# A change to a kernel

A Trainium2 kernel in raw Bass. Each change is traced through the code before it is run; then its result is given, and at the end why.

## The inputs

From the reference program:

~~~python
kernel_name = 'mk_pixart_seq_d2_seqx_r4_7b0447'
~~~

The reference program's inputs, by name, type and shape:

~~~text
x: float32 [8, 112, 256]
ctx_1024: float32 [8, 375, 256]
cond_1024: float32 [8, 256]
L0_xcond_Wq: float32 [256, 256]
L0_xcond_bq: float32 [256]
L0_xcond_Wkv: float32 [256, 512]
L0_xcond_bkv: float32 [512]
L0_xcond_Wp: float32 [256, 256]
L0_xcond_bp: float32 [256]
L0_xcond_Wss_q: float32 [256, 512]
L0_xcond_bss_q: float32 [512]
L0_xcond_Wss_kv: float32 [256, 512]
L0_xcond_bss_kv: float32 [512]
L1_xcond_ada_w: float32 [256, 1536]
L1_xcond_ada_b: float32 [1536]
L1_xcond_qkv_w: float32 [256, 768]
L1_xcond_qkv_b: float32 [768]
L1_xcond_self_o_w: float32 [256, 256]
L1_xcond_self_o_b: float32 [256]
L1_xcond_norm2_g: float32 [256]
L1_xcond_norm2_b: float32 [256]
L1_xcond_q_w: float32 [256, 256]
L1_xcond_q_b: float32 [256]
L1_xcond_kv_w: float32 [256, 512]
L1_xcond_kv_b: float32 [512]
L1_xcond_cross_o_w: float32 [256, 256]
L1_xcond_cross_o_b: float32 [256]
L1_xcond_mlp_w1: float32 [256, 1024]
L1_xcond_mlp_b1: float32 [1024]
L1_xcond_mlp_w2: float32 [1024, 256]
L1_xcond_mlp_b2: float32 [256]
~~~

## The kernel

This version passes the check below. Parts that the changes do not touch are left out, as marked.

~~~python
from contextlib import ExitStack
import numpy as np
import concourse.bass as bass
from concourse import mybir
F32 = mybir.dt.float32
BF16 = mybir.dt.bfloat16
ALU = mybir.AluOpType
ACT = mybir.ActivationFunctionType
AX_X = mybir.AxisListType.X
P = 128
B, T, L, C = 8, 112, 375, 256
H, D = 16, 16
CH = C // P
HC = P // D
HID = 4 * C
KEYS = [min(P, L - k) for k in range(0, L, P)]
NT = len(KEYS)
PAIRS = B // 2
SCALE = float(D) ** -0.5
TERMS_K = [0, 1, 0, 1, 2, 0]
TERMS_Q = [0, 0, 1, 1, 0, 2]
NTERM = len(TERMS_K)
WIDE = B * T + P - T
QUAD = 4
DEEP = NTERM * D
AUG = DEEP + 3
MODS = [("q_scale", 1.0), ("q_bias", 0.0), ("kv_scale", 1.0), ("kv_bias", 0.0),
        ("shift_msa", 0.0), ("scale_msa", 1.0), ("shift_mlp", 0.0), ("scale_mlp", 1.0)]
def wait(eng, sem, count):
    if isinstance(count, int) and count <= 0:
        return
    eng.wait_ge(sem, count)
def wait_all(eng, pairs):
    for sem, count in pairs:
        eng.wait_ge(sem, count)
class Parts:
    def __init__(self, tensor, vector, scalar, gpsimd, sync, **more):
        self.tensor, self.vector, self.scalar, self.gpsimd, self.sync = tensor, vector, scalar, gpsimd, sync
        self.more = more
class Room:
    def __init__(self, space):
        self.space, self.at = space, 0
    def take(self, shape, dt=F32):
        words = int(np.prod(shape[1:])) * (2 if dt == BF16 else 4) // 4
        view = self.space[0:shape[0], self.at:self.at + words]
        self.at += words
        if dt == BF16:
            view = view.bitcast(BF16)
        names = "abcd"[:len(shape) - 1]
        if len(names) == 1:
            return view
        return view.rearrange(f"p ({' '.join(names)}) -> p {' '.join(names)}", **dict(zip(names[1:], shape[2:])))
class Semaphores:
    def __init__(self, nc):
        self.nc, self.all = nc, []
    def new(self, name):
        self.all.append(self.nc.alloc_semaphore(name))
        return self.all[-1]
    def __enter__(self):
        return self
    def __exit__(self, *_):
        self.nc.clear_and_free_semaphores(self.all)
        self.nc.all_engine_barrier()
class Shared:
    pass
def allocate(nc, ctx, dram):
    sh = Shared()
    def sb(name, shape, dt=F32):
        return ctx.enter_context(nc.sbuf_tensor(name, shape, dt))
    sh.dram = dram
    sh.bank = [ctx.enter_context(nc.psum_tensor(f"bank{i}", [P, 512], F32)) for i in range(8)]
    sh.ident = sb("ident", [P, P])
    sh.ident_bf = sb("ident_bf", [P, P], BF16)
    sh.x = sb("x_tokens", [T, B, C])
    sh.ctx = sb("ctx_tokens", [P, B, NT, C])
    sh.ctx_mean = sb("ctx_mean", [P, B, NT])
    sh.ctx_rstd = sb("ctx_rstd", [P, B, NT])
    sh.zero = sb("zero", [P, L])
    sh.silu_t = sb("silu_t", [P, CH, B])
    sh.mod = sb("mod", [P, len(MODS), CH, B])
    gates = [sb(f"gate{g}", [P, B * C]) for g in range(2)]
    sh.gate_space = gates
    sh.gate = [g[0:T, :].rearrange("t (b c) -> t b c", c=C) for g in gates]
    sh.wq0 = sb("wq0", [P, CH, C])
    sh.wkv0 = sb("wkv0", [P, CH, 2 * C])
    sh.wo0 = sb("wo0", [P, CH, C])
    sh.wqkv1 = sb("wqkv1", [P, CH, 3 * C])
    sh.wo1 = sb("wo1", [P, CH, C])
    sh.wq2 = sb("wq2", [P, CH, C])
    sh.wkv2 = sb("wkv2", [P, CH, 2 * C])
    sh.wo2 = sb("wo2", [P, CH, C])
    sh.bcol = sb("bias_columns", [P, 9, CH])
    sh.bhid = sb("bias_hidden", [P, HID // P])
    sh.brow = sb("bias_rows", [P, 7, C])
    sh.q_all = sb("q_stack_all", [AUG, H, WIDE], BF16)
    k_space = sb("k_stack_all", [P, H, WIDE], BF16)
    sh.k_all = k_space[0:AUG]
    mod_w = k_space[:, :, :].rearrange("p h n -> p (h n)").bitcast(F32)
    sh.wss = mod_w[:, 0:CH * 4 * C].rearrange("p (k n) -> p k n", k=CH)
    sh.ctx_t = [mod_w[:, i * CH * L:(i + 1) * CH * L].rearrange("p (c n) -> p c n", c=CH) for i in range(4)]
    at = 4 * CH * L
    sh.w1 = mod_w[:, at:at + CH * HID].rearrange("p (k n) -> p k n", k=CH)
    sh.w2 = mod_w[:, at + CH * HID:at + 2 * CH * HID].rearrange("p (k n) -> p k n", n=C)
    sh.wada = mod_w[:, at:at + CH * 6 * C].rearrange("p (k n) -> p k n", k=CH)
    sh.v_space = sb("v_all", [P, B * H * (D + 1)])
    sh.v_all = sh.v_space[0:T, :].rearrange("t (b h e) -> t b h e", b=B, h=H)
    sh.k_space = sb("k_stack", [P, 2 * H * NT * P // 2])
    stack = Room(sh.k_space)
    sh.k_st = [stack.take([AUG, H, NT * P], BF16) for i in range(2)]
    sh.v_sb = [sb(f"v_tokens{i}", [P, NT, H, D + 1]) for i in range(2)]
    return sh
BIAS_COLS = ["bq0", "bk0", "bq1", "bk1", "g2", "b2", "bq2", "bk2", "spare"]
BIAS_ROWS = ["bv0", "bp0", "bv1", "bo1", "bv2", "bo2", "bmlp2"]
def load(nc, sh, ctx, sems, ins):
    def sb(name, shape, dt=F32):
        return ctx.enter_context(nc.sbuf_tensor(name, shape, dt))
# ... lines 117 to 122 left out
    cond_in, ctx_zero, zeroed, ident_set, half_set = (
        sems.new(n) for n in ("cond_in", "ctx_zero", "zeroed", "ident_set", "half_set"))
# ... lines 125 to 127 left out
    sh.mod_in = sems.new("mod_in")
    sh.x_in = sems.new("x_in")
    sh.wq_in = sems.new("wq_in")
    sh.ctx_in = sems.new("ctx_in")
    sh.w_in = sems.new("w_in")
    sh.late_in = sems.new("late_in")
    sh.mod_done = sems.new("mod_done")
    sh.ctx_stats_done = sems.new("ctx_stats_done")
    sh.consts_done = sems.new("consts_done")
    def chunks(w):
        return w.rearrange("(k p) n -> p k n", p=P)
    def col(v):
        return v.rearrange("(k p) -> p k", p=P)
# ... lines 141 to 169 left out
    def gpsimd(pool):
        pool.memset(sh.ident[:, :], 0.0).then_inc(zeroed, 1)
        pool.memset(sh.ident_bf[:, :], 0.0).then_inc(zeroed, 1)
        pool.wait_ge(zeroed, 2)
        for m in (sh.ident, sh.ident_bf):
            pool.affine_select(out=m[:, :], in_=m[:, :], compare_op=ALU.not_equal, fill=1.0,
                               base=0, pattern=[[-1, P]], channel_multiplier=1).then_inc(ident_set, 1)
        pool.memset(half[:, :, :], -0.5).then_inc(half_set, 1)
    def gpsimd_late(pool):
        for s in range(2):
            pool.memset(sh.v_sb[s][:, :, :, D:D + 1], 1.0).then_inc(sh.consts_done, 1)
        pool.memset(sh.zero[:, :], 0.0).then_inc(sh.consts_done, 1)
        pool.memset(sh.q_all[:, :, B * T:], 0.0).then_inc(sh.consts_done, 1)
        pool.wait_ge(half_set, 1)
        pool.wait_ge(veps_done, 1)
        pool.tensor_tensor(sh.ctx_rstd[:, :, :], veps[:, :, :], half[:, :, :], ALU.pow).then_inc(sh.ctx_stats_done, 1)
    def scalar(act):
        act.wait_ge(cond_in, 16)
        act.activation(e[:, :], cond[:, :], ACT.Exp, scale=-1.0).then_inc(exp_done, 1)
    def vector(dve):
        dve.memset(sh.ctx[96:P, :, NT - 1, :], 0.0).then_inc(ctx_zero, 1)
        dve.wait_ge(exp_done, 1)
        dve.tensor_scalar(den[:, :], e[:, :], 1.0, None, ALU.add).then_inc(silu_step, 1)
        dve.wait_ge(silu_step, 1)
        dve.reciprocal(sig[:, :], den[:, :]).then_inc(silu_step, 1)
        dve.wait_ge(silu_step, 2)
        dve.tensor_tensor(silu[:, :], cond[:, :], sig[:, :], ALU.mult).then_inc(silu_ready, 1)
        dve.wait_ge(silu_t_psum, 1)
        dve.tensor_copy(sh.silu_t[:, :, :], sh.bank[6][:, 0:CH * B].rearrange("p (k b) -> p k b", b=B)).then_inc(silu_t_ready, 1)
    def vector_mod(dve):
        dve.wait_ge(mod_psum, 1)
        mp = sh.bank[7][:, 0:4 * CH * B].rearrange("p (m k b) -> p m k b", k=CH, b=B)
        for m in range(4):
            for k in range(CH):
                dve.tensor_scalar(sh.mod[:, m, k, :], mp[:, m, k, :], bmod[:, m, k:k + 1], MODS[m][1], ALU.add, ALU.add).then_inc(sh.mod_done, 1)
    def vector_late(dve):
        dve.memset(sh.bank[4][:, :], 0.0).then_inc(sh.consts_done, 1)
        dve.wait_ge(sh.ctx_in, 16 * NT)
        for b in range(B):
# ... lines 209 to 214 left out
        dve.wait_ge(aggr_done, B * NT)
        dve.tensor_scalar(veps[:, :, :], mv[:, :, :, 1], 1e-5, None, ALU.add).then_inc(veps_done, 1)
        dve.tensor_copy(sh.ctx_mean[:, :, :], mv[:, :, :, 0]).then_inc(sh.ctx_stats_done, 1)
    def tensor(pe):
        pe.wait_ge(silu_ready, 1)
        pe.wait_ge(ident_set, 2)
        for k in range(CH):
            last = pe.transpose(sh.bank[6][:, k * B:(k + 1) * B], silu[:, k * P:(k + 1) * P], sh.ident[0:B, 0:B])
        last.then_inc(silu_t_psum, 1)
        pe.wait_ge(silu_t_ready, 1)
        pe.wait_ge(sh.mod_in, 16 * 6)
        for m in range(4):
            for k in range(CH):
                o = (m * CH + k) * B
                for kk in range(CH):
                    last = pe.matmul(sh.bank[7][:, o:o + B], sh.wss[:, kk, m * C + k * P:m * C + (k + 1) * P],
                                     sh.silu_t[:, kk, :], start=kk == 0, stop=kk == CH - 1)
        last.then_inc(mod_psum, 1)
    return Parts(tensor, vector, scalar, gpsimd, sync, gpsimd_late=gpsimd_late, vector_mod=vector_mod, vector_late=vector_late)
def modulate_second(nc, sh, ctx, sems, ins):
    def sb(name, shape, dt=F32):
        return ctx.enter_context(nc.sbuf_tensor(name, shape, dt))
# ... lines 237 to 241 left out
    sh.gate_in = sems.new("gate_in")
    sh.mod1_done = sems.new("mod1_done")
# ... lines 244 to 246 left out
    def sync(sp):
        with nc.allow_non_contiguous_dma(reason="biases, a few KB in all"):
            for m, at in enumerate(part_at):
                sp.dma_start(bmod[:, m, :], ada_b[at:at + C].rearrange("(k p) -> p k", p=P)).then_inc(bias_in, 16)
            for g, at in enumerate(gate_at):
                sp.dma_start(bgate[:, g, :], ada_b[at:at + C].partition_broadcast(B)).then_inc(bias_in, 16)
        sp.wait_ge(gates_ready, 2)
        sp.dma_start(sh.dram["gate"], gates[:, :, :]).then_inc(gate_dram, 16)
        sp.wait_ge(gate_dram, 16)
        for g in range(2):
            sp.dma_start(sh.gate[g], sh.dram["gate"][:, g, :].partition_broadcast(T)).then_inc(sh.gate_in, 16)
    def vector(dve):
        dve.wait_ge(bias_in, 16 * 6)
        dve.wait_ge(mod_psum, 1)
        mp = sh.bank[6][:, 0:4 * CH * B].rearrange("p (m k b) -> p m k b", k=CH, b=B)
        for m in range(4):
            for k in range(CH):
                dve.tensor_scalar(sh.mod[:, 4 + m, k, :], mp[:, m, k, :], bmod[:, m, k:k + 1], MODS[4 + m][1], ALU.add, ALU.add).then_inc(sh.mod1_done, 1)
        dve.wait_ge(gate_psum, 1)
        for g in range(2):
            dve.tensor_tensor(gates[:, g, :], sh.bank[7][0:B, g * C:(g + 1) * C], bgate[:, g, :], ALU.add).then_inc(gates_ready, 1)
    def tensor(pe):
        for m in range(4):
            for k in range(CH):
                o = (m * CH + k) * B
                for kk in range(CH):
                    last = pe.matmul(sh.bank[6][:, o:o + B], sh.wada[:, kk, part_at[m] + k * P:part_at[m] + (k + 1) * P],
                                     sh.silu_t[:, kk, :], start=kk == 0, stop=kk == CH - 1)
        last.then_inc(mod_psum, 1)
        for g in range(2):
            for kk in range(CH):
                last = pe.matmul(sh.bank[7][0:B, g * C:(g + 1) * C], sh.silu_t[:, kk, :],
                                 sh.wada[:, kk, gate_at[g]:gate_at[g] + C], start=kk == 0, stop=kk == CH - 1)
        last.then_inc(gate_psum, 1)
    return Parts(tensor, vector, None, None, sync, gate_psum=gate_psum, gates_ready=gates_ready)
def project(nc, sh, ctx, sems, name, eps, scale_of, bias_of, wq, bq, qkv, rooms, tensor_first=(), scalar_first=(), k_first=(), v_first=()):
    N4 = QUAD * T
    QUADS = B // QUAD
    def sb(n, shape, dt=F32):
        return ctx.enter_context(nc.sbuf_tensor(f"{name}_{n}", shape, dt))
    def sem(n):
        return sems.new(f"{name}_{n}")
    stats, mv = sb("stats", [T, B, 6]), sb("mv", [T, B, 2])
    veps, half, rstd = (sb(n, [T, B]) for n in ("veps", "half", "rstd"))
    def place(n, shape, dt=F32):
        room = rooms.get(n.split("_")[-1].rstrip("01"))
        return room.take(shape, dt) if room else sb(n, shape, dt)
    xn = place("xn", [T, B, C])
    xt = [place(f"xt{i}", [P, CH, N4]) for i in range(QUADS)]
    kinds = ["q", "k"] if qkv else ["q"]
    NK = len(kinds)
    full = {k: place(f"{k}_full", [P, CH, N4]) for k in kinds}
# ... lines 299 to 306 left out
    stacked = [sem(f"stacked{i}") for i in range(QUADS)]
    all_of = {"q": sh.q_all, "k": sh.k_all}
    banks_of = {"q": sh.bank[2:4], "k": sh.bank[4:6]}
    bias_col = {"q": qb, "k": sh.bcol[:, 3, :]}
    terms = {"q": TERMS_Q, "k": TERMS_K}
    def vector_norm(dve, first=()):
# ... lines 313 to 320 left out
        dve.wait_ge(aggr_done, B)
        dve.tensor_scalar(veps[:, :], mv[:, :, 1], eps, None, ALU.add).then_inc(veps_done, 1)
        dve.tensor_scalar(qb[:, :], bq, SCALE, None, ALU.mult).then_inc(qb_set, 1)
        dve.wait_ge(rstd_done, 1)
# ... lines 325 to 327 left out
    def vector(dve):
        for i in range(QUADS):
            for n, k in enumerate(kinds):
                at = NK * i + n
                dve.wait_ge(full_done, CH * (at + 1))
                wait(dve, written, 16 * (at - NK + 1))
                dve.tensor_copy(part[k][:, 0, :, :], full[k][:, :, :]).then_inc(split, 1)
                dve.wait_ge(split, 4 * at + 1)
# ... lines 336 to 340 left out
            if qkv:
                for j in range(0, QUAD, 2):
# ... lines 343 to 345 left out
                    dve.tensor_tensor(sh.v_all[:, b:b + 2, :, 0:D],
                                      sh.bank[6 + j // 2][0:T, :].rearrange("t (j h d) -> t j h d", j=2, d=D),
                                      sh.brow[0:T, 2:3, :].rearrange("t o (h d) -> t o h d", d=D).broadcast_to([T, 2, H, D]),
                                      ALU.add).then_inc(v_done, 1)
    def gpsimd(pool):
        pool.memset(half[:, :], -0.5).then_inc(half_set, 1)
        pool.wait_ge(half_set, 1)
        pool.wait_ge(veps_done, 1)
        pool.tensor_tensor(rstd[:, :], veps[:, :], half[:, :], ALU.pow).then_inc(rstd_done, 1)
    def scalar(act):
        act.wait_ge(qb_set, 1)
        wait_all(act, scalar_first)
        for i in range(QUADS):
            for c in range(CH):
                act.wait_ge(xt_psum, CH * i + c + 1)
                for j in range(QUAD):
                    b = QUAD * i + j
                    act.activation(xt[i][:, c, j * T:(j + 1) * T], sh.bank[c][:, j * T:(j + 1) * T], ACT.Identity,
                                   bias=bias_of(c, b), scale=scale_of(c, b)).then_inc(xt_done, 1)
            for n, k in enumerate(kinds):
                at = NK * i + n
                wait(act, split, 4 * (at - NK + 1))
                for m in range(CH):
                    act.wait_ge(proj_psum, CH * at + m + 1)
                    act.activation(full[k][:, m, :], banks_of[k][m][:, 0:N4], ACT.Identity,
                                   bias=bias_col[k][:, m:m + 1], scale=SCALE if k == "q" else 1.0).then_inc(full_done, 1)
    def tensor(pe):
        for i in range(QUADS):
            pe.wait_ge(xn_done, QUAD * (i + 1))
            wait(pe, xt_done, CH * QUAD * i)
            for c in range(CH):
                for j in range(QUAD):
                    last = pe.transpose(sh.bank[c][:, j * T:(j + 1) * T], xn[:, QUAD * i + j, c * P:(c + 1) * P], sh.ident[0:T, 0:T])
                last.then_inc(xt_psum, 1)
            if i == 0:
                wait_all(pe, tensor_first)
            pe.wait_ge(xt_done, CH * QUAD * (i + 1))
            for n, k in enumerate(kinds):
                for m in range(CH):
                    wait(pe, full_done, CH * (NK * (i - 1) + n) + m + 1)
                    for c in range(CH):
                        last = pe.matmul(banks_of[k][m][:, 0:N4], wq[:, c, n * C + m * P:n * C + (m + 1) * P], xt[i][:, c, :],
                                         start=c == 0, stop=c == CH - 1)
                    last.then_inc(proj_psum, 1)
            if qkv:
                if i == 0:
                    wait_all(pe, v_first)
                for j in range(0, QUAD, 2):
                    wait(pe, v_done, 2 * (i - 1) + j // 2 + 1)
                    for jj in (j, j + 1):
                        for c in range(CH):
                            last = pe.matmul(sh.bank[6 + j // 2][0:T, (jj - j) * C:(jj - j + 1) * C], xt[i][:, c, jj * T:(jj + 1) * T],
                                             wq[:, c, 2 * C:3 * C], start=c == 0, stop=c == CH - 1)
                    last.then_inc(v_psum, 1)
    def sync(sp):
        for i in range(QUADS):
            for n, k in enumerate(kinds):
                at = NK * i + n
                sp.wait_ge(split, 4 * (at + 1))
                d = sh.dram[f"{k}_parts"]
                sp.dma_start(d[i].rearrange("t c p n -> p t c n"), part[k][:, :, :, :]).then_inc(written, 16)
                sp.wait_ge(written, 16 * (at + 1))
                if k == "k" and i == 0:
                    wait_all(sp, k_first)
                for s, w in enumerate(terms[k]):
                    sp.dma_start(all_of[k][s * D:(s + 1) * D, :, i * N4:(i + 1) * N4],
                                 d[i, w].rearrange("c (h d) n -> d (c h) n", d=D)).then_inc(stacked[i], 16)
    return Parts(tensor, vector, scalar, gpsimd, sync, vector_norm=vector_norm,
                 stacked=stacked, stacked_count=16 * NTERM * NK,
                 banks_read=[(full_done, CH * NK * QUADS)] + ([(v_done, 2 * QUADS)] if qkv else []),
                 x_read=[(xn_done, B)])
def attend(nc, sh, ctx, sems, name, cross, ln, wkv, bk, bv_row, wo, bo_row, gate, stacks, first):
    keys = KEYS if cross else [T]
    nt = len(keys)
    nk = sum(keys)
    GH = 4
    NG = H // GH
    NU = NG * nt
    HS = 1 if cross else 4
    NS = H // HS
    LAG = 1 if cross else 2
    S_AT = [0, 2, 4, 6, 8, 10, 12, 14, 16, 16, 16, 16, 16, 16] if cross else [0, 1, 2, 3, 4, 4]
    K0, K1, V0, V1, T0, T1 = range(6)
    FILL_AT = {0: K0, 3: K1, 6: V0, 8: V1, 10: T0, 12: T1} if cross else {}
    MID_AT = {5: 0, 6: 1}
    NORM_AT = 4
    MAX_AT = 9 if cross else 4
    TAIL_AT = {7: 0, 10: 1, 11: 2} if cross else {1: 0, 2: 1, 3: 2}
    def sb(n, shape, dt=F32):
        return ctx.enter_context(nc.sbuf_tensor(f"{name}_{n}", shape, dt))
    def sem(n):
        return sems.new(f"{name}_{n}")
    score, score_t, pv, cx, ta, tb = [sh.bank[0], sh.bank[1]], [sh.bank[2], sh.bank[3]], sh.bank[4], sh.bank[5], sh.bank[6], sh.bank[7]
    prob = [sb(f"prob{i}", [P, GH * T]) for i in range(2)]
    nmax, nrest, nparts = sb("nmax", [T, H]), sb("nrest", [T, H]), sb("nparts", [T, P // H, H], BF16)
    nm_t = sb("nm_t", [3 * H, T], BF16)
    pv_sb = sb("pv_sb", [P, NG * T])
    rden = sb("rden", [T, H])
    on = sb("on", [T, C])
    ot = sb("ot", [P, CH, T])
    zero = sh.zero[:, :]
    gated = sb("gated", [T, C])
    bog = sb("bog", [T, C])
    if cross:
        xn = sb("xn", [P, NT, C])
        ct, kf, kr = sh.ctx_t[0:2], sh.ctx_t[2], sh.ctx_t[3]
        kp = sb("kp", [P, 3, CH, L], BF16)
    xn_done, fill_psum, fill_read, rest_done, mid_done, split = (
        sem(n) for n in ("xn_done", "fill_psum", "fill_read", "rest_done", "mid_done", "split"))
    k_written = [sem(f"k_written{c}") for c in range(CH)]
    stacked = [[sem(f"stacked{s}{c}") for c in range(CH)] for s in range(2)]
    v_loaded = [sem(f"v_loaded{s}") for s in range(2)]
    s_psum, max_done, nm_step, nm_psum, nm_done = (sem(n) for n in ("s_psum", "max_done", "nm_step", "nm_psum", "nm_done"))
    nm_written = sem("nm_written")
    nparts_set, pad_set = sem("nparts_set"), sem("pad_set")
    nm_in = [sem(f"nm_in{s}") for s in range(2)]
    st_psum, exp_done, pv_psum, pv_read = (sem(n) for n in ("st_psum", "exp_done", "pv_psum", "pv_read"))
    tail1, rden_done, on_done, tail2, ot_done, tail3, fin, base_done, bog_done, gated_done = (
        sem(n) for n in ("tail1", "rden_done", "on_done", "tail2", "ot_done", "tail3", "fin", "base_done", "bog_done", "gated_done"))
    def has_fill(slot, k):
        b = slot + (2 if k in (K0, K1) else 1 if k in (V0, V1) else 3)
        return not isinstance(slot, int) or 0 <= b < B
    def fill_no(slot, k):
        if isinstance(slot, int):
            return sum(has_fill(s, j) for s in range(-3, slot) for j in range(6)) + sum(has_fill(slot, j) for j in range(k))
        return 6 * slot + 12 + k
    def pe_fill(pe, slot, k, par):
        wait(pe, fill_read, fill_no(slot, k))
        if k in (K0, K1):
            m = k - K0
            for c in range(CH):
                ins_ = pe.matmul(cx[:, 0:L], wkv[:, c, m * P:(m + 1) * P], ct[par][:, c, :], start=c == 0, stop=c == CH - 1)
        elif k in (V0, V1):
            for t in ((0, 1) if k == V0 else (2,)):
                rows = keys[t]
                for c in range(CH):
                    ins_ = pe.matmul(cx[0:rows, (t % 2) * C:(t % 2 + 1) * C], ct[1 - par][:, c, t * P:t * P + rows], wkv[:, c, C:2 * C],
                                     start=c == 0, stop=c == CH - 1)
        else:
            c = k - T0
            if c == 0:
                wait(pe, xn_done, NT * (slot + 4))
            for t, rows in enumerate(keys):
                ins_ = pe.transpose(cx[:, t * P:t * P + rows], xn[0:rows, t, c * P:(c + 1) * P], sh.ident[0:rows, 0:rows])
        ins_.then_inc(fill_psum, 1)
    def pe_scores(pe, b, par, lo, hi, cnt):
        for i in range(lo, hi):
            if i == 0 and isinstance(b, int) and b < 2:
                pe.wait_ge(stacks.more["stacked"][b], stacks.more["stacked_count"])
            if cross and i == 0:
                pe.wait_ge(stacked[par][0], cnt * 16 * NTERM)
            if cross and i * HS == HC:
                pe.wait_ge(stacked[par][1], cnt * 16 * NTERM)
            wait(pe, max_done, NS * b + i - 1)
            for h in range(i * HS, (i + 1) * HS):
                o = (h - i * HS) * T
                w = L if cross else T
                keys_h = sh.k_st[par][0:DEEP, h, 0:w] if cross else sh.k_all[0:DEEP, h, bass.ds(b * T, T)]
                ins_ = pe.matmul(score[i % 2][:, o:o + w], sh.q_all[0:DEEP, h, bass.ds(b * T, P)], keys_h, start=True, stop=True)
            ins_.then_inc(s_psum, 1)
    def pe_max_t(pe, b):
        pe.wait_ge(nm_step, 4 * b + 4)
        pe.transpose(tb[:, CH * T:CH * T + T // 2].bitcast(BF16), nparts[:, :, :].rearrange("t a h -> t (a h)"),
                     sh.ident_bf[0:T, 0:T]).then_inc(nm_psum, 1)
    def pe_scores_t(pe, b, par, u, cnt):
        g, t = u // nt, u % nt
        if u == 0:
            pe.wait_ge(nm_in[par], 16 * cnt)
        wait(pe, exp_done, NU * b + u - 1)
        for j in range(GH):
            h = g * GH + j
            keys_h = sh.k_st[par][0:AUG, h, t * P:(t + 1) * P] if cross else sh.k_all[0:AUG, h, bass.ds(b * T, P)]
            ins_ = pe.matmul(score_t[u % 2][:, j * T:(j + 1) * T], keys_h, sh.q_all[0:AUG, h, bass.ds(b * T, T)],
                             start=True, stop=True)
        ins_.then_inc(st_psum, 1)
    def pe_values(pe, b, slot, par, u, cnt):
        g, t = u // nt, u % nt
        if u == 0:
            wait(pe, pv_read, b)
            if cross:
                wait(pe, fill_read, fill_no(slot - 1, V1) + 1)
            else:
                pe.wait_ge(v_loaded[par], 16 * cnt)
        pe.wait_ge(exp_done, NU * b + u + 1)
        rows = keys[t]
        for j in range(GH):
            h = g * GH + j
            ins_ = pe.matmul(pv[32 * j:32 * j + D + 1, g * T:(g + 1) * T], sh.v_sb[par][0:rows, t, h, :],
                             prob[u % 2][0:rows, j * T:(j + 1) * T], start=t == 0, stop=t == nt - 1)
        ins_.then_inc(pv_psum, 1)
    def pe_tail(pe, b, step, last):
        if step == 0:
            pe.wait_ge(pv_read, b + 1)
            for g in range(NG):
                ins_ = pe.transpose(ta[0:T, g * P:(g + 1) * P], pv_sb[:, g * T:(g + 1) * T], sh.ident[:, :])
            ins_.then_inc(tail1, 1)
        elif step == 1:
            pe.wait_ge(on_done, b + 1)
            pe.wait_ge(nm_done, B if last else b + 3)
            for c in range(CH):
                ins_ = pe.transpose(tb[:, c * T:(c + 1) * T], on[:, c * P:(c + 1) * P], sh.ident[0:T, 0:T])
            ins_.then_inc(tail2, 1)
        else:
            pe.wait_ge(ot_done, b + 1)
            for c in range(CH):
                ins_ = pe.matmul(ta[0:T, 0:C], ot[:, c, :], wo[:, c, :], start=c == 0, stop=c == CH - 1)
            ins_.then_inc(tail3, 1)
    def pe_slot(pe, b, par, cnt, has_e, has_s, has_tail, tail_last=False):
        for u in range(NU + 1):
            if has_e and u < NU:
                pe_scores_t(pe, b, par, u, cnt[0])
            if has_tail and u in TAIL_AT:
                pe_tail(pe, b - 1, TAIL_AT[u], tail_last)
            if u in FILL_AT and has_fill(b, FILL_AT[u]):
                pe_fill(pe, b, FILL_AT[u], par)
            if has_s:
                pe_scores(pe, b + LAG, (par + LAG) % 2, S_AT[u], S_AT[u + 1], cnt[1])
                if u == MAX_AT:
                    pe_max_t(pe, b + LAG)
            if has_e and u > 0:
                pe_values(pe, b, b, par, u - 1, cnt[0])
        if has_tail:
            pe.wait_ge(fin, b)
    def act_slot(act, b, par, has_e, has_tail):
        for u in range(NU + 1):
            if has_e and u < NU:
                rows = keys[u % nt]
                act.wait_ge(st_psum, NU * b + u + 1)
                wait(act, pv_psum, NU * b + u - 1)
                act.activation(prob[u % 2][0:rows, :], score_t[u % 2][0:rows, 0:GH * T], ACT.Exp).then_inc(exp_done, 1)
            if has_tail and TAIL_AT.get(u) == 1:
                act.wait_ge(tail2, b)
                act.activation(ot[:, :, :], tb[:, 0:CH * T].rearrange("p (c n) -> p c n", c=CH), ACT.Copy).then_inc(ot_done, 1)
            if FILL_AT.get(u) in (K0, K1) and has_fill(b, K0):
                m = FILL_AT[u] - K0
                act.wait_ge(fill_psum, fill_no(b, K0 + m) + 1)
                act.activation(kf[:, m, :], cx[:, 0:L], ACT.Identity, bias=bk[:, m:m + 1])
                wait(act, k_written[m], 16 * (b + 2))
                act.activation(kp[:, 0, m, :], cx[:, 0:L], ACT.Identity, bias=bk[:, m:m + 1]).then_inc(fill_read, 1)
            if cross and u in MID_AT and has_fill(b, K0):
                m = MID_AT[u]
                act.wait_ge(rest_done, CH * (b + 2) + m + 1)
                act.activation(kp[:, 1, m, :], kr[:, m, :], ACT.Copy).then_inc(mid_done, 1)
            if FILL_AT.get(u) in (T0, T1) and has_fill(b, T0):
                c = FILL_AT[u] - T0
                act.wait_ge(fill_psum, fill_no(b, T0 + c) + 1)
                if ln:
                    act.activation(ct[1 - par][:, c, :], cx[:, 0:L], ACT.Identity, bias=sh.mod[:, 3, c, bass.ds(b + 3, 1)],
                                   scale=sh.mod[:, 2, c, bass.ds(b + 3, 1)]).then_inc(fill_read, 1)
                else:
                    act.activation(ct[1 - par][:, c, :], cx[:, 0:L], ACT.Copy).then_inc(fill_read, 1)
        if has_e:
            act.wait_ge(pv_psum, NU * b + NU)
            wait(act, tail1, b)
            act.activation(pv_sb[:, :], pv[:, 0:NG * T], ACT.Copy).then_inc(pv_read, 1)
    def dve_norm_context(dve, b):
        if not isinstance(b, int) or b > 0:
            dve.wait_ge(fill_psum, fill_no(b - 4, T1) + 1)
        for t in range(NT):
            x_in = sh.ctx[:, bass.ds(b, 1), t, :]
            if ln:
                dve.tensor_scalar(xn[:, t, :], x_in, sh.ctx_mean[:, bass.ds(b, 1), t], sh.ctx_rstd[:, bass.ds(b, 1), t],
                                  ALU.subtract, ALU.mult).then_inc(xn_done, 1)
            else:
                dve.tensor_copy(xn[:, t, :], x_in).then_inc(xn_done, 1)
    def dve_slot(dve, b, par, has_e, has_s, has_tail, norm_next):
        for u in range(NU + 1):
            if has_tail and TAIL_AT.get(u) == 0:
                dve.wait_ge(tail1, b)
                tp = ta[0:T, :].rearrange("t (h e) -> t h e", e=32)
                dve.reciprocal(rden[:, :], tp[:, :, D]).then_inc(rden_done, 1)
                dve.wait_ge(rden_done, b)
                dve.tensor_tensor(on[:, :].rearrange("t (h d) -> t h d", d=D), tp[:, :, 0:D],
                                  rden[:, :].rearrange("t (h o) -> t h o", o=1).broadcast_to([T, H, D]), ALU.mult).then_inc(on_done, 1)
            if has_tail and TAIL_AT.get(u) == 2:
                xb = sh.x[:, bass.ds(b - 1, 1), :].rearrange("t o c -> t (o c)")
                dve.wait_ge(tail3, b)
                dve.wait_ge(base_done, b)
                if gate is None:
                    dve.tensor_tensor(xb, ta[0:T, 0:C], xb, ALU.add).then_inc(fin, 1)
                else:
                    dve.tensor_tensor(gated[:, :], ta[0:T, 0:C], sh.gate[gate][:, bass.ds(b - 1, 1), :].rearrange("t o c -> t (o c)"),
                                      ALU.mult).then_inc(gated_done, 1)
                    dve.wait_ge(gated_done, b)
                    dve.tensor_tensor(xb, gated[:, :], xb, ALU.add).then_inc(fin, 1)
            if FILL_AT.get(u) in (V0, V1) and has_fill(b, V0):
                k = FILL_AT[u]
                dve.wait_ge(fill_psum, fill_no(b, k) + 1)
                wait(dve, pv_psum, NU * b)
                for t in ((0, 1) if k == V0 else (2,)):
                    rows = keys[t]
                    ins_ = dve.tensor_tensor(sh.v_sb[1 - par][0:rows, t, :, 0:D],
                                             cx[0:rows, (t % 2) * C:(t % 2 + 1) * C].rearrange("p (h d) -> p h d", d=D),
                                             sh.brow[0:rows, bv_row, :].rearrange("p (h d) -> p h d", d=D), ALU.add)
                ins_.then_inc(fill_read, 1)
            if norm_next and u == NORM_AT:
                dve_norm_context(dve, b + 3)
            if has_s:
                n = b + LAG
                for i in range(S_AT[u], S_AT[u + 1]):
                    dve.wait_ge(s_psum, NS * n + i + 1)
                    if i == 0:
                        wait(dve, nm_step, 4 * n)
                    w = L if cross else T
                    dve.tensor_reduce(nmax[:, i * HS:(i + 1) * HS], score[i % 2][0:T, 0:HS * w].rearrange("t (h k) -> t h k", k=w),
                                      AX_X, ALU.max, negate=True).then_inc(max_done, 1)
            if has_s and u == MAX_AT:
                dve.wait_ge(max_done, NS * (n + 1))
                wait(dve, nm_psum, n)
                dve.tensor_copy(nparts[:, 0, :], nmax[:, :]).then_inc(nm_step, 1)
                dve.wait_ge(nm_step, 4 * n + 1)
                dve.tensor_tensor(nrest[:, :], nmax[:, :], nparts[:, 0, :], ALU.subtract).then_inc(nm_step, 1)
                dve.wait_ge(nm_step, 4 * n + 2)
                dve.tensor_copy(nparts[:, 1, :], nrest[:, :]).then_inc(nm_step, 1)
                dve.wait_ge(nm_step, 4 * n + 3)
                dve.tensor_tensor(nparts[:, 2, :], nrest[:, :], nparts[:, 1, :], ALU.subtract).then_inc(nm_step, 1)
                dve.wait_ge(nm_psum, n + 1)
                wait(dve, nm_written, 16 * n)
                dve.tensor_copy(nm_t[:, :], tb[0:3 * H, CH * T:CH * T + T // 2].bitcast(BF16)).then_inc(nm_done, 1)
    def pool_slot(pool, b, has_e):
        if has_e:
            xb = sh.x[:, bass.ds(b, 1), :].rearrange("t o c -> t (o c)")
            if gate is None:
                pool.tensor_tensor(xb, xb, sh.brow[0:T, bo_row, :], ALU.add).then_inc(base_done, 1)
            else:
                wait(pool, base_done, b)
                pool.tensor_tensor(bog[:, :], sh.gate[gate][:, bass.ds(b, 1), :].rearrange("t o c -> t (o c)"),
                                   sh.brow[0:T, bo_row, :], ALU.mult).then_inc(bog_done, 1)
                pool.wait_ge(bog_done, b + 1)
                pool.tensor_tensor(xb, xb, bog[:, :], ALU.add).then_inc(base_done, 1)
        if cross and has_fill(b, K0):
            for m in range(CH):
                n = CH * (b + 2) + m
                pool.wait_ge(fill_read, fill_no(b, K0 + m) + 1)
                pool.tensor_tensor(kr[:, m, :], kf[:, m, :], kp[:, 0, m, :], ALU.subtract).then_inc(rest_done, 1)
                pool.wait_ge(mid_done, n + 1)
                pool.tensor_tensor(kp[:, 2, m, :], kr[:, m, :], kp[:, 1, m, :], ALU.subtract).then_inc(split, 1)
    def sp_write_keys(sp, b, par, m):
        sp.wait_ge(split, CH * b + m + 1)
        sp.dma_start(sh.dram["ctx_k"][par, :, m, :, :].rearrange("t p n -> p t n"), kp[:, :, m, :]).then_inc(k_written[m], 16)
    def sp_load_half(sp, b, par, c):
        wait(sp, st_psum, NU * (b - 2) + (NU // 2) * (c + 1))
        sp.wait_ge(k_written[c], 16 * (b + 1))
        for s, w in enumerate(TERMS_K):
            sp.dma_start(sh.k_st[par][s * D:(s + 1) * D, c * HC:(c + 1) * HC, 0:L],
                         sh.dram["ctx_k"][par, w, c, :, :].rearrange("(h d) n -> d h n", d=D)).then_inc(stacked[par][c], 16)
    def sp_load_max(sp, b, par, cnt):
        sp.wait_ge(nm_done, b + 1)
        wait(sp, nm_in[par], 16 * (cnt - 1))
        sp.dma_start(sh.dram["nmax"][par], nm_t[:, :]).then_inc(nm_written, 16)
        sp.wait_ge(nm_written, 16 * (b + 1))
        sp.dma_start(sh.q_all[DEEP:AUG, :, bass.ds(b * T, T)], sh.dram["nmax"][par].rearrange("(a h) n -> a h n", a=3)).then_inc(nm_in[par], 16)
    def sp_load_values(sp, b, par):
        wait(sp, pv_psum, NU * (b - 1))
        sp.dma_start(sh.v_sb[par][0:T, 0, :, :], sh.v_all[:, bass.ds(b, 1), :, :]).then_inc(v_loaded[par], 16)
    def sp_slot(sp, b, par, cnt, has_s, has_load):
        if has_load and cross:
            sp_write_keys(sp, b + 2, par, 0)
            sp_write_keys(sp, b + 2, par, 1)
            sp_load_half(sp, b + 2, par, 0)
        elif has_load:
            sp_load_values(sp, b + 2, par)
        if has_s:
            sp_load_max(sp, b + LAG, (par + LAG) % 2, cnt[1])
        if has_load and cross:
            sp_load_half(sp, b + 2, par, 1)
    def pipeline(eng, slot):
        def peeled(b):
            slot(b, b % 2, (b // 2 + 1, (b + LAG) // 2 + 1))
        for b in range(-3, 1):
            peeled(b)
        with eng.Fori(0, 2) as i:
            slot(2 * i + 1, 1, (i + 1, i + 2))
            slot(2 * i + 2, 0, (i + 2, i + 1 + LAG))
        for b in range(5, B + 1):
            peeled(b)
    def within(b, ahead):
        return not isinstance(b, int) or 0 <= b + ahead < B
    def tensor(pe):
        wait_all(pe, first["tensor"])
        pe.wait_ge(nparts_set, 3 if cross else 1)
        pipeline(pe, lambda b, par, cnt: pe_slot(pe, b, par, cnt, within(b, 0), within(b, LAG), within(b, -1),
                                                 isinstance(b, int) and b + 2 >= B))
    def scalar(act):
        wait_all(act, first["scalar"])
        pipeline(act, lambda b, par, cnt: act_slot(act, b, par, within(b, 0), within(b, -1)))
    def vector(dve):
        wait_all(dve, first["vector"])
        dve.memset(nparts[:, 3:, :], 0.0).then_inc(nparts_set, 1)
        if cross:
            for s in range(2):
                dve.memset(sh.k_st[s][:, :, L:], 0.0).then_inc(pad_set, 1)
            dve.wait_ge(pad_set, 2)
            for s in range(2):
                dve.memset(sh.k_st[s][DEEP:AUG, :, :], 1.0).then_inc(nparts_set, 1)
        pipeline(dve, lambda b, par, cnt: dve_slot(dve, b, par, within(b, 0), within(b, LAG), within(b, -1),
                                                   cross and within(b, 3)))
    def gpsimd(pool):
        wait_all(pool, first["gpsimd"])
        pipeline(pool, lambda b, par, cnt: pool_slot(pool, b, within(b, 0)))
    def sync(sp):
        wait_all(sp, first["sync"])
        pipeline(sp, lambda b, par, cnt: sp_slot(sp, b, par, cnt, within(b, LAG), within(b, 2)))
    return Parts(tensor, vector, scalar, gpsimd, sync)
def phase_mlp(nc, sh, ins, out):
    N2 = 2 * T
    NH = HID // P
    with ExitStack() as ctx:
        semaphores = ctx.enter_context(Semaphores(nc))
        def sb(n, shape, dt=F32):
            return ctx.enter_context(nc.sbuf_tensor(f"mlp_{n}", shape, dt))
        def sem(n):
            return semaphores.new(f"mlp_{n}")
# ... lines 759 to 766 left out
        xt_psum, xt_done, h_psum, hid_done, y_psum, y_step, stored = (
            sem(n) for n in ("xt_psum", "xt_done", "h_psum", "hid_done", "y_psum", "y_step", "stored"))
        xt_bank, y_bank = sh.bank[0], sh.bank[7]
        def norm(dve, p):
            for j in range(2):
                dve.bn_stats(stats[:, j, :], sh.x[:, bass.ds(2 * p + j, 1), :]).then_inc(stats_done, 1)
            dve.wait_ge(stats_done, 2 * p + 2)
            dve.memset(pause[:, :], 0.0)
            for j in range(2):
                dve.bn_aggr(mv[:, j, :], stats[:, j, :]).then_inc(aggr_done, 1)
            dve.wait_ge(aggr_done, 2 * p + 2)
            dve.tensor_scalar(veps[:, :], mv[:, :, 1], 1e-6, None, ALU.add).then_inc(veps_done, 1)
            dve.wait_ge(rstd_done, p + 1)
            wait(dve, xt_psum, p)
            for j in range(2):
                dve.tensor_scalar(xn[:, j, :], sh.x[:, bass.ds(2 * p + j, 1), :], mv[:, j, 0:1], rstd[:, j:j + 1],
                                  ALU.subtract, ALU.mult).then_inc(xn_done, 1)
        def modulate(dve, p):
            dve.wait_ge(xt_psum, p + 1)
            for c in range(CH):
                for j in range(2):
                    o = (c * 2 + j) * T
                    dve.tensor_scalar(xt[:, c, j * T:(j + 1) * T], xt_bank[:, o:o + T], sh.mod[:, 7, c, bass.ds(2 * p + j, 1)],
                                      sh.mod[:, 6, c, bass.ds(2 * p + j, 1)], ALU.mult, ALU.add).then_inc(xt_done, 1)
        def finish(dve, p):
            dve.wait_ge(y_psum, p + 1)
            dve.tensor_tensor(y[:, :, :], y_bank[0:T, :].rearrange("t (j c) -> t j c", j=2),
                              sh.brow[0:T, 6:7, :].broadcast_to([T, 2, C]), ALU.add).then_inc(y_step, 1)
            dve.wait_ge(y_step, 3 * p + 1)
            dve.tensor_tensor(yg[:, :, :], y[:, :, :], sh.gate[1][:, bass.ds(2 * p, 2), :], ALU.mult).then_inc(y_step, 1)
            dve.wait_ge(y_step, 3 * p + 2)
            wait(dve, stored, 16 * p)
            dve.tensor_tensor(yo[:, :, :], yg[:, :, :], sh.x[:, bass.ds(2 * p, 2), :], ALU.add).then_inc(y_step, 1)
        def transposes(pe, p):
            pe.wait_ge(xn_done, 2 * p + 2)
            wait(pe, xt_done, 4 * p)
            for c in range(CH):
                for j in range(2):
                    o = (c * 2 + j) * T
                    last = pe.transpose(xt_bank[:, o:o + T], xn[:, j, c * P:(c + 1) * P], sh.ident[0:T, 0:T])
            last.then_inc(xt_psum, 1)
        def first_matmuls(pe, p):
            pe.wait_ge(xt_done, 4 * p + 4)
            for m in range(NH):
                wait(pe, hid_done, NH * p + m - 3)
                for c in range(CH):
                    last = pe.matmul(sh.bank[1 + m % 4][:, 0:N2], w1[:, c, m * P:(m + 1) * P], xt[:, c, :],
                                     start=c == 0, stop=c == CH - 1)
                last.then_inc(h_psum, 1)
        def second_matmuls(pe, p):
            wait(pe, y_step, 3 * p - 2)
            for j in range(2):
                for m in range(NH):
                    if j == 0:
                        pe.wait_ge(hid_done, NH * p + m + 1)
                    last = pe.matmul(y_bank[0:T, j * C:(j + 1) * C], hid[:, m, j * T:(j + 1) * T], w2[:, m, :],
                                     start=m == 0, stop=m == NH - 1)
            last.then_inc(y_psum, 1)
        with nc.Block() as block:
            @block.sync
            def _(sp):
                with sp.Fori(0, PAIRS) as p:
                    sp.wait_ge(y_step, 3 * p + 3)
                    sp.dma_start(out[bass.ds(2 * p, 2)].rearrange("j n c -> n j c"), yo[:, :, :]).then_inc(stored, 16)
                sp.wait_ge(stored, 16 * PAIRS)
            @block.gpsimd
            def _(pool):
                pool.memset(half[:, :], -0.5).then_inc(half_set, 1)
                pool.wait_ge(half_set, 1)
                with pool.Fori(0, PAIRS) as p:
                    pool.wait_ge(veps_done, p + 1)
                    pool.tensor_tensor(rstd[:, :], veps[:, :], half[:, :], ALU.pow).then_inc(rstd_done, 1)
            @block.vector
            def _(dve):
                norm(dve, 0)
                modulate(dve, 0)
                norm(dve, 1)
                modulate(dve, 1)
                finish(dve, 0)
                with dve.Fori(1, PAIRS - 1) as p:
                    norm(dve, p + 1)
                    modulate(dve, p + 1)
                    finish(dve, p)
                finish(dve, PAIRS - 1)
            @block.scalar
            def _(act):
                def hidden(p):
                    for m in range(NH):
                        act.wait_ge(h_psum, NH * p + m + 1)
                        if m == 0:
                            wait(act, y_psum, p)
                        act.activation(hid[:, m, :], sh.bank[1 + m % 4][:, 0:N2], ACT.Gelu_apprx_tanh,
                                       bias=sh.bhid[:, m:m + 1]).then_inc(hid_done, 1)
                hidden(0)
                with act.Fori(1, PAIRS) as p:
                    hidden(p)
            @block.tensor
            def _(pe):
                transposes(pe, 0)
                first_matmuls(pe, 0)
                transposes(pe, 1)
                second_matmuls(pe, 0)
                with pe.Fori(1, PAIRS - 1) as p:
                    first_matmuls(pe, p)
                    transposes(pe, p + 1)
                    second_matmuls(pe, p)
                first_matmuls(pe, PAIRS - 1)
                second_matmuls(pe, PAIRS - 1)
def modulation(sh, m):
    return lambda c, b: sh.mod[:, m, c, b:b + 1]
def first_layer(nc, sh, ins):
    with ExitStack() as ctx:
        sems = ctx.enter_context(Semaphores(nc))
        ld = load(nc, sh, ctx, sems, ins)
        NM = 4 * CH
# ... lines 882 to 884 left out
        w_all = 16 * 9
        at = attend(nc, sh, ctx, sems, "a0", True, True, sh.wkv0, sh.bcol[:, 1, :], 0, sh.wo0, 1, None, pj, {
            "tensor": pj.more["banks_read"] + [(sh.mod_done, NM), (sh.w_in, w_all), (sh.consts_done, 5)],
            "scalar": [(sh.consts_done, 5)],
# ... lines 889 to 892 left out
        def _(sp):
            ld.sync(sp)
            pj.sync(sp)
            at.sync(sp)
            sp.wait_ge(sh.late_in, 16 * 6)
        @block.gpsimd
        def _(pool):
            ld.gpsimd(pool)
            pj.gpsimd(pool)
            ld.more["gpsimd_late"](pool)
            at.gpsimd(pool)
        @block.scalar
        def _(act):
            ld.scalar(act)
            pj.scalar(act)
            at.scalar(act)
        @block.vector
        def _(dve):
            ld.vector(dve)
            pj.more["vector_norm"](dve, [(sh.wq_in, 16 * 10)])
            ld.more["vector_mod"](dve)
            pj.vector(dve)
            ld.more["vector_late"](dve)
            at.vector(dve)
        @block.tensor
        def _(pe):
            ld.tensor(pe)
            pj.tensor(pe)
            at.tensor(pe)
def self_attention(nc, sh, ins):
    with ExitStack() as ctx:
        sems = ctx.enter_context(Semaphores(nc))
        md = modulate_second(nc, sh, ctx, sems, ins)
        stack = Room(sh.k_space)
        pj = project(nc, sh, ctx, sems, "p1", 1e-6, modulation(sh, 5), modulation(sh, 4), sh.wqkv1, sh.bcol[:, 2, :], True,
                     {n: stack for n in ("full", "rest", "part")},
                     scalar_first=[(sh.mod1_done, 4 * CH)], k_first=[(md.more["gate_psum"], 1)],
                     v_first=[(sh.mod1_done, 4 * CH), (md.more["gates_ready"], 2)])
        sh.pad_set = sems.new("pad_set")
# ... lines 932 to 936 left out
        def _(sp):
            md.sync(sp)
            pj.sync(sp)
            at.sync(sp)
        @block.gpsimd
        def _(pool):
            pj.gpsimd(pool)
            pool.wait_ge(md.more["gate_psum"], 1)
            pool.memset(sh.k_all[:, :, B * T:], 0.0).then_inc(sh.pad_set, 1)
            pool.memset(sh.v_all[:, :, :, D:D + 1], 1.0).then_inc(sh.pad_set, 1)
            pool.wait_ge(sh.pad_set, 2)
            pool.memset(sh.k_all[96:AUG, :, :], 1.0).then_inc(sh.pad_set, 1)
            pool.wait_ge(sh.pad_set, 3)
            at.gpsimd(pool)
        @block.scalar
        def _(act):
            pj.scalar(act)
            at.scalar(act)
        @block.vector
        def _(dve):
            pj.more["vector_norm"](dve)
            md.vector(dve)
            pj.vector(dve)
            at.vector(dve)
        @block.tensor
        def _(pe):
            md.tensor(pe)
            pj.tensor(pe)
            pe.wait_ge(sh.pad_set, 3)
            at.tensor(pe)
# ... lines 967 to 976 left out
        def _(sp):
            sp.dma_start(sh.w1, ins["L1_xcond_mlp_w1"].rearrange("(k p) n -> p k n", p=P)).then_inc(mlp_in, 16)
            sp.dma_start(sh.w2, ins["L1_xcond_mlp_w2"].rearrange("(k p) n -> p k n", p=P)).then_inc(mlp_in, 16)
            pj.sync(sp)
            at.sync(sp)
            sp.wait_ge(mlp_in, 32)
        @block.gpsimd
        def _(pool):
            pj.gpsimd(pool)
            at.gpsimd(pool)
        @block.scalar
        def _(act):
            pj.scalar(act)
            at.scalar(act)
        @block.vector
        def _(dve):
            pj.more["vector_norm"](dve)
            pj.vector(dve)
            at.vector(dve)
        @block.tensor
        def _(pe):
            pj.tensor(pe)
            at.tensor(pe)
def build(nc, ins, out):
    dram = {
        "gate": nc.dram_tensor("gate_rows", (B, 2, C), F32, kind="Internal").ap(),
        "q_parts": nc.dram_tensor("q_parts", (B // QUAD, 3, CH, P, QUAD * T), BF16, kind="Internal").ap(),
        "k_parts": nc.dram_tensor("k_parts", (B // QUAD, 3, CH, P, QUAD * T), BF16, kind="Internal").ap(),
        "ctx_k": nc.dram_tensor("ctx_k_parts", (2, 3, CH, P, L), BF16, kind="Internal").ap(),
        "nmax": nc.dram_tensor("nmax_parts", (2, 3 * H, T), BF16, kind="Internal").ap(),
    }
    with ExitStack() as ctx:
        sh = allocate(nc, ctx, dram)
# ... lines 1010 to 1013 left out
_OUT = ((B, T, C), "float32")
def kernel(**inputs):
# ... lines 1016 to 1021 left out
    for name, value in inputs.items():
        a = _np.ascontiguousarray(value)
        arrays[f"in_{name}_dram"] = a
        ins[name] = nc.dram_tensor(f"in_{name}_dram", a.shape, _mybir.dt.from_np(a.dtype), kind="ExternalInput").ap()
    out = nc.dram_tensor("out_0_dram", _OUT[0], _mybir.dt.from_np(_np.dtype(_OUT[1])), kind="ExternalOutput").ap()
# ... lines 1027 to 1030 left out
~~~

## The check

Each version is built for the chip and then run in the instruction-level simulator with its race detector on. The run must end, and the outputs must be finite and agree with the reference within bounds. A version can fail by a data race, a semaphore race, a deadlock, NaN or inf, wrong values, a read of memory that it has not written, or a refusal by the build. The simulator fills memory that was never written with NaN and refuses most reads of bytes that still belong to an earlier tile.

## Change 1, to the kernel above

~~~diff
--- before.py
+++ after.py
@@ -428,14 +428,14 @@
     K0, K1, V0, V1, T0, T1 = range(6)
     FILL_AT = {0: K0, 3: K1, 6: V0, 8: V1, 10: T0, 12: T1} if cross else {}
     MID_AT = {5: 0, 6: 1}
-    NORM_AT = 4
+    NORM_AT = 7
     MAX_AT = 9 if cross else 4
-    TAIL_AT = {7: 0, 10: 1, 11: 2} if cross else {1: 0, 2: 1, 3: 2}
+    TAIL_AT = {10: 0, 11: 1, 12: 2} if cross else {1: 0, 2: 1, 3: 2}
     def sb(n, shape, dt=F32):
         return ctx.enter_context(nc.sbuf_tensor(f"{name}_{n}", shape, dt))
     def sem(n):
         return sems.new(f"{name}_{n}")
-    score, score_t, pv, cx, ta, tb = [sh.bank[0], sh.bank[1]], [sh.bank[2], sh.bank[3]], sh.bank[4], sh.bank[5], sh.bank[6], sh.bank[7]
+    score, score_t, pv, cx, tb = [sh.bank[0], sh.bank[1], sh.bank[7]], [sh.bank[2], sh.bank[3]], sh.bank[4], sh.bank[5], sh.bank[6]
     prob = [sb(f"prob{i}", [P, GH * T]) for i in range(2)]
     nmax, nrest, nparts = sb("nmax", [T, H]), sb("nrest", [T, H]), sb("nparts", [T, P // H, H], BF16)
     nm_t = sb("nm_t", [3 * H, T], BF16)
@@ -496,12 +496,12 @@
                 pe.wait_ge(stacked[par][0], cnt * 16 * NTERM)
             if cross and i * HS == HC:
                 pe.wait_ge(stacked[par][1], cnt * 16 * NTERM)
-            wait(pe, max_done, NS * b + i - 1)
+            wait(pe, max_done, NS * b + (i - 2 if i else 0))
             for h in range(i * HS, (i + 1) * HS):
                 o = (h - i * HS) * T
                 w = L if cross else T
                 keys_h = sh.k_st[par][0:DEEP, h, 0:w] if cross else sh.k_all[0:DEEP, h, bass.ds(b * T, T)]
-                ins_ = pe.matmul(score[i % 2][:, o:o + w], sh.q_all[0:DEEP, h, bass.ds(b * T, P)], keys_h, start=True, stop=True)
+                ins_ = pe.matmul(score[i % 3][:, o:o + w], sh.q_all[0:DEEP, h, bass.ds(b * T, P)], keys_h, start=True, stop=True)
             ins_.then_inc(s_psum, 1)
     def pe_max_t(pe, b):
         pe.wait_ge(nm_step, 4 * b + 4)
@@ -536,19 +536,21 @@
     def pe_tail(pe, b, step, last):
         if step == 0:
             pe.wait_ge(pv_read, b + 1)
+            pe.wait_ge(nm_done, B if last else b + 3)
+            if last:
+                wait(pe, fin, b)
             for g in range(NG):
-                ins_ = pe.transpose(ta[0:T, g * P:(g + 1) * P], pv_sb[:, g * T:(g + 1) * T], sh.ident[:, :])
+                ins_ = pe.transpose(tb[0:T, g * P:(g + 1) * P], pv_sb[:, g * T:(g + 1) * T], sh.ident[:, :])
             ins_.then_inc(tail1, 1)
         elif step == 1:
             pe.wait_ge(on_done, b + 1)
-            pe.wait_ge(nm_done, B if last else b + 3)
             for c in range(CH):
                 ins_ = pe.transpose(tb[:, c * T:(c + 1) * T], on[:, c * P:(c + 1) * P], sh.ident[0:T, 0:T])
             ins_.then_inc(tail2, 1)
         else:
             pe.wait_ge(ot_done, b + 1)
             for c in range(CH):
-                ins_ = pe.matmul(ta[0:T, 0:C], ot[:, c, :], wo[:, c, :], start=c == 0, stop=c == CH - 1)
+                ins_ = pe.matmul(tb[0:T, 0:C], ot[:, c, :], wo[:, c, :], start=c == 0, stop=c == CH - 1)
             ins_.then_inc(tail3, 1)
     def pe_slot(pe, b, par, cnt, has_e, has_s, has_tail, tail_last=False):
         for u in range(NU + 1):
@@ -564,8 +566,6 @@
                     pe_max_t(pe, b + LAG)
             if has_e and u > 0:
                 pe_values(pe, b, b, par, u - 1, cnt[0])
-        if has_tail:
-            pe.wait_ge(fin, b)
     def act_slot(act, b, par, has_e, has_tail):
         for u in range(NU + 1):
             if has_e and u < NU:
@@ -612,7 +612,7 @@
         for u in range(NU + 1):
             if has_tail and TAIL_AT.get(u) == 0:
                 dve.wait_ge(tail1, b)
-                tp = ta[0:T, :].rearrange("t (h e) -> t h e", e=32)
+                tp = tb[0:T, :].rearrange("t (h e) -> t h e", e=32)
                 dve.reciprocal(rden[:, :], tp[:, :, D]).then_inc(rden_done, 1)
                 dve.wait_ge(rden_done, b)
                 dve.tensor_tensor(on[:, :].rearrange("t (h d) -> t h d", d=D), tp[:, :, 0:D],
@@ -622,9 +622,9 @@
                 dve.wait_ge(tail3, b)
                 dve.wait_ge(base_done, b)
                 if gate is None:
-                    dve.tensor_tensor(xb, ta[0:T, 0:C], xb, ALU.add).then_inc(fin, 1)
+                    dve.tensor_tensor(xb, tb[0:T, 0:C], xb, ALU.add).then_inc(fin, 1)
                 else:
-                    dve.tensor_tensor(gated[:, :], ta[0:T, 0:C], sh.gate[gate][:, bass.ds(b - 1, 1), :].rearrange("t o c -> t (o c)"),
+                    dve.tensor_tensor(gated[:, :], tb[0:T, 0:C], sh.gate[gate][:, bass.ds(b - 1, 1), :].rearrange("t o c -> t (o c)"),
                                       ALU.mult).then_inc(gated_done, 1)
                     dve.wait_ge(gated_done, b)
                     dve.tensor_tensor(xb, gated[:, :], xb, ALU.add).then_inc(fin, 1)
@@ -647,7 +647,7 @@
                     if i == 0:
                         wait(dve, nm_step, 4 * n)
                     w = L if cross else T
-                    dve.tensor_reduce(nmax[:, i * HS:(i + 1) * HS], score[i % 2][0:T, 0:HS * w].rearrange("t (h k) -> t h k", k=w),
+                    dve.tensor_reduce(nmax[:, i * HS:(i + 1) * HS], score[i % 3][0:T, 0:HS * w].rearrange("t (h k) -> t h k", k=w),
                                       AX_X, ALU.max, negate=True).then_inc(max_done, 1)
             if has_s and u == MAX_AT:
                 dve.wait_ge(max_done, NS * (n + 1))
~~~

### Trace

1. The hunks, in order.
 - `NORM_AT` goes 4 to 7, and the cross `TAIL_AT` goes {7,10,11} to {10,11,12}.
 - `ta` (bank 6) disappears, `tb` moves from bank 7 to bank 6, and bank 7 becomes `score[2]`.
 - `pe_scores` waits on `max_done` at `NS * b + (i - 2 if i else 0)` and writes `score[i % 3]`.
 - `pe_tail` step 0 takes over the `nm_done` wait, gains a `fin` wait for `last`, and writes `tb`. Step 1 loses the `nm_done` wait. Step 2 writes `tb`.
 - `pe_slot` loses `pe.wait_ge(fin, b)`.
 - DVE reads `tb` instead of `ta`, and reduces from `score[i % 3]`.

2. Step indices. Cross has NU = 4*3 = 12, so `range(NU + 1)` reaches u=12 and `TAIL_AT` 12 is visited. Self keeps {1,2,3} within range(5). No use of `ta` remains in `attend`, which is printed whole.

3. Score rotation. Score i overwrites the bank of score i-3, so the reduces 0..i-3 of this batch must be done, a count of NS*b + i-2.
 - Cross, b=0: i=0, 1, 2 give 0, -1, 0, and `wait` skips them all. At i=3 the count is 1, which is reduce 0 on bank 0.
 - Cross, b=1: the previous batch ended with i=15 on index 0, i=14 on index 2 and i=13 on index 1. At i=0 the wait is 16, so all of batch 0 is reduced. i=1 and i=2 then write indices 1 and 2, already free. At i=15 the wait is 29, so reduce 12 (index 0) is finished.
 - Self, NS=4: i=3 of b waits 4b+1, which is reduce 0 on index 0, and next i=0 waits 4(b+1).
 - DVE uses the same `i % 3`. It reads 375 columns (cross) or 448 (self), which the matmuls have just written. The rotation agrees on both sides.

4. Is bank 7 free at the first score? In the first layer, bank 7 holds the modulation sums, and `first["tensor"]` includes `(sh.mod_done, NM)`, incremented by the DVE reads. In self attention, bank 7 holds gates and then V. `v_first` orders the gates with `gates_ready`, and `banks_read` holds `(v_done, 2 * QUADS)`. The list self attention passes as `first` is left out, as is the start of the second cross phase. The second cross `project` uses neither bank 6 nor 7, since its V branch needs `qkv`. PE used bank 7 as `tb` and bank 6 as `ta` here already, so these entry orders were needed before too.

5. Bank 6 now holds four things: the max transpose (columns 224:280), step 0 (0:512), step 1 (0:224) and step 2 (0:256). These overlap, so each succession needs an order.
 - Step 0 to step 1: PE waits `on_done, b + 1`. That increment is on the op reading `tp[:, :, 0:D]`, and it follows a `rden_done` wait covering the reciprocal. Closed.
 - Step 1 to step 2: PE waits `ot_done, b + 1`, incremented by ACT's read of `tb[:, 0:CH * T]`. Closed.
 - Step 2 to DVE: `dve.wait_ge(tail3, b)`.

6. Step 2's data to the next max transpose: columns 224:256 overlap, and no wait on `fin` remains there. In self slot s, DVE reads `tb` at u=3, and the max transpose is at u=4 behind `nm_step, 4 * b + 4`. Those four `nm_step` increments belong to DVE instructions placed after the fin read. The Trainium skill's PSUM page calls the VectorE queue strict FIFO, and its VectorE page has a held-back next op start after the pipe empties. The last of the four `nm_step` ops also waits on its predecessors through semaphores, and `max_done` is waited in full first. In the gated form, `gated_done` is waited even before `fin`. For cross, fin is at u=12 of slot s-1 and the max transpose at u=9 of slot s, with 16 reduces between. The order holds.

7. Max transpose to step 0. With tail batch b = s-1, the non-last wait is `nm_done >= s+2`, so batch s+1's maximum has been read from `tb`.
 - Cross, s=1: batch 2's maximum is transposed at u=9 of slot 1 and step 0 comes at u=10. The wait is 3 and is reached.
 - Self, s=1: batch 2 was handled in slot 0 at u=4. Batch 3's transpose comes later, at u=4 of slot 1, after step 6's order.
 - Slots 6, 7, 8: `last` waits for B=8. Cross batch 7 is done at slot 6 u=9, self batch 7 at slot 5 u=4.

8. Is the previous fin read done before step 0 overwrites `tb`? Non-last cross: DVE's nm copy of batch s+1 (slot s, u=9) follows fin of slot s-1. Non-last self, slot 5: count 7 is batch 6, from slot 4 u=4, after that slot's fin at u=3. Slots 7 and 8 issue no new maximum, so that implication would fail there. `wait(pe, fin, b)` gives 5, 6, 7 for slots 6, 7, 8, exactly the preceding batches. This closes the removed slot-end wait within `attend`.

9. Can the later cross tail deadlock? In slot s at u=9, DVE does the nm steps, PE answers with `pe_max_t`, and DVE copies after `nm_written, 16*n`, which belongs to the previous batch.
 - u=10: PE step 0, then fill T0. DVE divides without another PE event.
 - u=11: PE step 1 needs `on_done`. ACT's exp(11) needs `pv_psum` 12s+10, from values(9) issued at PE u=10, and then waits `tail2`.
 - u=12: PE step 2 needs `ot_done` and then does T1. DVE finishes.
 - The end-of-slot ACT wait on `tail1, b` is met from u=10.
 No cycle appears.

10. The moved norm: DVE at u=7 waits for T1 of slot s-1, issued at PE u=12 of that slot. T0 at u=10 waits `xn_done, NT * (slot + 4)`. At s=-3 that is 3, the three norm writes. PE up to u=9 does not need `xn`. Scores 14, 15 at u=7 wait only on older reduces. Closed.

11. Does the last `fin` increment (8) lose its only waiter before `clear_and_free_semaphores`? PE no longer waits for it after slot 8. The clear runs on exit, and the layer's Block end stands between. A barrier as described is a drain plus wait on every engine, and drain waits for idle. That Block's exit is not printed, so this remains a small risk rather than a finding.

12. Accumulation: PE issues the two step-2 matmuls consecutively with `start=c == 0`, so no other group in bank 6 clears its bits between them. The transposes here do not accumulate.

13. Weighing: no certain fault was found. The riskiest access is the max transpose over columns 224:256 after step 2. It is closed by `pe.wait_ge(nm_step, 4 * b + 4)` with DVE order. The last slots are closed by `wait(pe, fin, b)`. The unwaited last `fin` is the leftover risk, as a semaphore race. The forecast is a pass.

Verdict before the run: it passes the check (chance of passing: 80 in 100).

### Result

The version passed the check.

## Why change 1 passed

A near version failed with a data race:

~~~text
PsumBankConflict: PSUM bank conflict (core 0): PE WRITE(bank6) and the earlier DVE READ(bank6) both use PSUM bank 6, partitions 0-31, and nothing orders them: the earlier instruction is DVE instruction #337 and engine PE is only synchronized with DVE instructions through #336.
Prior Instruction I-1694 : DVE TensorTensor wait:S[a0_base_done]>=6 out=[dt.float32@x_tokens_set+1280:[[2048, 112], [1, 256]]] in=[dt.float32@bank6_set:[[512, 112], [1, 256]], dt.float32@x_tokens_set+1280:[[2048, 112], [1, 256]]] op=AluOpType.add  update:S[a0_fin]++1
[cut]
~~~

From that version to this one:

~~~diff
--- before.py
+++ after.py
@@ -538,4 +538,6 @@
             pe.wait_ge(pv_read, b + 1)
             pe.wait_ge(nm_done, B if last else b + 3)
+            if last:
+                wait(pe, fin, b)
             for g in range(NG):
                 ins_ = pe.transpose(tb[0:T, g * P:(g + 1) * P], pv_sb[:, g * T:(g + 1) * T], sh.ident[:, :])
~~~

The weak place is bank 6 between one batch's last read and the next batch's first transpose. The old `pe.wait_ge(fin, b)` at slot end is gone, so step 0 of `pe_tail` must wait for DVE's add that reads `tb[0:T, 0:C]`.

In earlier slots `nm_done` does it. DVE's `nm_t` copy comes after the previous slot's `fin` on the same in-order queue, and PE waits for that copy. In cross attention batch 7's copy is the last, in slot 6. After it `nm_done` stays at 8, so in slots 7 and 8 the wait says nothing about a newer `fin`. There `if last: wait(pe, fin, b)` supplies 6 and 7.

The near version lacks those two lines. Its message names the DVE add with `a0_base_done` at 6, which is batch 5's `fin` in slot 6. The part of the message shown does not print PE's conflicting write; by the code, PE's next write to bank 6 after that read's data is the step-0 transpose for batch 6 in slot 7. PE was synchronized through DVE #336 only, one short of the read, #337.

The message gives the checker's rule. The Trainium skill's PSUM page gives the chip's reason for it: two engines in one bank and quadrant at once raise an error.

The trace in hindsight. The forecast was right. Step 8 decided it: it found that slots 7 and 8 issue no new maximum, and that `wait(pe, fin, b)` gives 5, 6, 7 for slots 6, 7, 8. The near run confirms the gap at batch 5's read. 

Step 13 ranked the max transpose over columns 224:256 as riskiest; the near run shows the late `fin` handover was the exposed one, which the same step also named. Step 4 rested on left-out `first` lists, and step 11 on an unprinted Block exit. The pass settles both doubts for the checker only. Step 6 leans on DVE's queue order; the chip was not run.

To carry over. When a change merges PSUM banks and drops a slot-end wait, check for each replacement wait whether its semaphore still advances in the final pipeline slots; a count already reached there orders no newer read.
